# A change to a kernel

A Trainium2 kernel in Tile. Each change is traced through the code before it is run; then its result is given, and at the end why.

## The inputs

The reference program's inputs, by name, type and shape:

~~~text
x: float32 [64, 32, 256]
ctx_512: float32 [64, 257, 128]
L0_xattn_Wq: float32 [256, 1024]
L0_xattn_Wk: float32 [128, 1024]
L0_xattn_Wv: float32 [128, 1024]
L0_xattn_Wo: float32 [1024, 256]
L0_xattn_bo: float32 [256]
L0_attn_Wq: float32 [256, 256]
L0_attn_bq: float32 [256]
L0_attn_Wk: float32 [256, 256]
L0_attn_bk: float32 [256]
L0_attn_Wv: float32 [256, 256]
L0_attn_bv: float32 [256]
L0_attn_Wo: float32 [256, 256]
L0_attn_bo: float32 [256]
L0_attn_nrope_freq: float32 [1]
L0_ffn_Wr: float32 [8, 256]
L0_ffn_br: float32 [8]
L0_ffn_Wl1: float32 [8, 256, 1024]
L0_ffn_bl1: float32 [8, 1024]
L0_ffn_Wl2: float32 [8, 512, 256]
L0_ffn_bl2: float32 [8, 256]
L0_ffn_biases_N: float32 [8]
~~~

## The kernel

This version passes the check below. Parts that the changes do not touch are left out, as marked.

~~~python
import math
from contextlib import ExitStack
import concourse.bass as bass
import concourse.tile as tile
from concourse import mybir
from concourse.masks import make_identity
from concourse._compat import with_exitstack
FP = mybir.dt.float32
U32 = mybir.dt.uint32
AF = mybir.ActivationFunctionType
ALU = mybir.AluOpType
AX = mybir.AxisListType
PSUM = bass.MemoryType.PSUM
PE = mybir.EngineType.PE
SP = mybir.EngineType.SP
DVE = mybir.EngineType.DVE
ACT = mybir.EngineType.Activation
POOL = mybir.EngineType.Pool
P = 128
D = 256
TOK = 2048
NT = TOK // P
SEQ = 32
NB = 64
KVD = 128
M = 257
MC = 2
ML = MC * P
XH = 16
HD = 64
AH = 4
NE = 8
HID = 512
CAP = TOK
RW = D + NE + 1
NBK = (2 * TOK) // P + NE - 1
B1 = 4 * HID
W1LEN = B1 + 8
W2LEN = 5 * D
WBUF = 3
EARLY = 12
EARLY_TILE = 9
SURE = 34 - EARLY
MOST = NBK - EARLY
EPS = 1e-5
BASE = 10000.0
MIN_L = 1.0 - 17 / 100.0
SDT_L = (BASE - MIN_L * BASE) * 2.0
ANGLE = 2.0 * math.pi / (SEQ - 1)
QK_SCALE = HD**-0.5
# ... lines 51 to 75 left out
):
    nc = tc.nc
    ctx.enter_context(tc.manual_schedule(engines={SP, PE}))
    const = ctx.enter_context(tc.tile_pool(name="const", bufs=1))
    def load(dst, src):
        nc.sync.dma_start(out=dst, in_=src)
    def later(dst, src):
        nc.gpsimd.dma_start(out=dst, in_=src)
    ident = const.tile([P, P], FP, name="ident")
    make_identity(nc, ident)
    minus_half = const.tile([P, 1], FP, name="minus_half")
    nc.gpsimd.memset(minus_half, -0.5)
    zero = const.tile([P, 1], FP, name="zero")
    nc.gpsimd.memset(zero, 0.0)
    wv_sb = const.tile([P, XH * HD], FP, name="wv_sb")
    wo_sb = const.tile([P, XH // 2, D], FP, name="wo_sb")
    xbo_bc = const.tile([P, D], FP, name="xbo_bc")
    last_sb = const.tile([P, NB], FP, name="last_sb")
    awqkv_sb = const.tile([P, 2, 3 * D], FP, name="awqkv_sb")
    awo_sb = const.tile([P, 2, D], FP, name="awo_sb")
    abqkv_bc = const.tile([P, 3 * D], FP, name="abqkv_bc")
    abo_bc = const.tile([P, D], FP, name="abo_bc")
    wr_bc = const.tile([P, NE, D], FP, name="wr_bc")
    br_bc = const.tile([P, NE], FP, name="br_bc")
    bn_bc = const.tile([P, NE], FP, name="bn_bc")
    base = const.tile([P, 1], FP, name="base")
    cos = const.tile([P, 1, 16], FP, name="cos")
    sin = const.tile([P, 1, 16], FP, name="sin")
    def iota(shape, pattern, start, by_partition, name):
        it = const.tile([P] + shape, FP, name=name)
        nc.gpsimd.iota(
            it,
            pattern,
            base=start,
            channel_multiplier=by_partition,
            allow_small_or_imprecise_dtypes=True,
        )
        return it
# ... lines 114 to 116 left out
    seen = const.tile([P, NE], FP, name="seen")
    tbe = ctx.enter_context(tc.tile_pool(name="tbe", bufs=1, side="right"))
    q0 = ctx.enter_context(tc.tile_pool(name="q0", bufs=1, side="right"))
    xp_ = ctx.enter_context(tc.tile_pool(name="xs", bufs=6))
    scoring = ExitStack()
    ps_s = scoring.enter_context(tc.tile_pool(name="ps_s", bufs=2, space=PSUM, side="right"))
    kp = scoring.enter_context(tc.tile_pool(name="k", bufs=2, side="right"))
    qp = scoring.enter_context(tc.tile_pool(name="q", bufs=2, side="right"))
    pp = scoring.enter_context(tc.tile_pool(name="p", bufs=2, side="right"))
    wqk_sb = q0.tile([P, 2 * XH * HD + XH // 2 * KVD], FP, tag="big", name="wqk_sb")
    wq_sb = wqk_sb[:, : 2 * XH * HD].rearrange("p (c k) -> p c k", c=2)
    wk_sb = wqk_sb[:, 2 * XH * HD :].rearrange("p (c k) -> p c k", k=KVD)
    class Table:
        def __init__(self, pool, n, done, name):
            self.n = n
            self.done = None
            self.other = pool.tile([P, n], FP, name=f"{name}_other")
            nc.gpsimd.memset(self.other, 1.0)
            self.pieces = self.formed(pool, n, done, name)
        def formed(self, pool, n, done, name):
            def small(shape, what, dt=FP):
                return pool.tile([P] + shape, dt, name=f"{name}_{what}")
            def over_blocks(op, a, b, what):
                by = small([n, NE], what + "_by")
                nc.vector.tensor_tensor(by, a, b, op)
                total = small([n, 1], what)
                nc.vector.tensor_reduce(total, by, AX.X, ALU.add)
                return by, total
# ... lines 145 to 197 left out
            yield
            def differ(a, b, part):
                lo, hi = eb[:, a : b - 1, 0], eb[:, a + 1 : b, 0]
                dst = self.other[:, a + 1 : b]
                if part:
                    lo, hi = eb[:, a:b, 0], eb[:, a:b, 0]
                    lo = lo.rearrange("p (q j) -> p q j", j=part)[:, :, :-1]
                    hi = hi.rearrange("p (q j) -> p q j", j=part)[:, :, 1:]
                    dst = self.other[:, a:b].rearrange("p (q j) -> p q j", j=part)[:, :, 1:]
                nc.vector.tensor_tensor(dst, hi, lo, ALU.not_equal)
            if done:
# ... lines 209 to 219 left out
            )
            yield
            self.gate = small([n], "gate")
            self.to = small([n], "to", U32)
            self.valid = None
            if done:
                place = small([n], "place")
                nc.vector.tensor_scalar(place, start, row, None, ALU.add)
                self.valid = small([n], "valid")
                nc.vector.tensor_tensor(self.valid, place, many, ALU.is_lt)
                nc.vector.tensor_tensor(first, place, first, ALU.is_ge)
                nc.vector.tensor_tensor(self.valid, self.valid, first, ALU.mult)
                self.spare = small([n], "spare")
# ... lines 233 to 237 left out
            else:
                self.done = small([1, NE], "done")
                nc.vector.tensor_reduce(
                    self.done[:, 0, :], self.mine.rearrange("p b e -> p e b"), AX.X, ALU.add
                )
        def number(self, k, i, most):
            return nc.values_load(
                self.meta[0:1, k, i : i + 1],
                engines=[SP],
                min_val=0,
                max_val=most,
                skip_runtime_bounds_check_because="formed from counts that bound it",
            )
    attn = ExitStack()
    with attn:
        ps_g = attn.enter_context(tc.tile_pool(name="ps_g", bufs=4, space=PSUM))
        vp = attn.enter_context(tc.tile_pool(name="v", bufs=2))
        ptp = attn.enter_context(tc.tile_pool(name="pt", bufs=2))
        t2p = attn.enter_context(tc.tile_pool(name="t2", bufs=2))
        wk = attn.enter_context(tc.tile_pool(name="wk", bufs=2))
        w1 = attn.enter_context(tc.tile_pool(name="w1", bufs=1))
        sm = attn.enter_context(tc.tile_pool(name="sm", bufs=4))
        xs, kvs = {}, {}
        def load_x(t):
            xs[t] = xp_.tile([P, D], FP, tag="x", name=f"x{t}")
            load(xs[t], x[t * P : (t + 1) * P, :])
        def load_keys(t):
            kvT = kp.tile([P, Q4, M], FP, tag="kvT", name=f"kvT{t}")
            load(kvT, ctx_t[:, Q4 * t : Q4 * t + Q4, :])
            kvs[t] = [kvT, None]
        def load_values(t):
            kvA = vp.tile([P, Q4, MC, KVD], FP, tag="kvA", name=f"kvA{t}")
            load(kvA, ctx_a[:, Q4 * t : Q4 * t + Q4, :, :])
            kvs[t][1] = kvA
# ... lines 272 to 288 left out
        def gtile(shape, name):
            return ps_g.tile(shape, FP, tag="g", name=name)
        moments = {}
        def moments_of(t, name):
            st = sm.tile([P, 6], FP, tag="st", name=f"st{name}{t}")
            mv = sm.tile([P, 2], FP, tag="mv", name=f"mv{name}{t}")
            nc.vector.bn_stats(st, xs[t])
            nc.vector.bn_aggr(mv, st)
            ve = sm.tile([P, 1], FP, tag="ve", name=f"ve{name}{t}")
            nc.vector.tensor_scalar(ve, mv[:, 1:2], EPS, None, ALU.add)
            rstd = sm.tile([P, 1], FP, tag="rstd", name=f"rstd{name}{t}")
            nc.gpsimd.tensor_tensor(rstd, ve, minus_half, ALU.pow)
            moments[name, t] = mv, rstd
        def normed(t, name, xn=None):
            if (name, t) not in moments:
                moments_of(t, name)
            mv, rstd = moments.pop((name, t))
            if xn is None:
                xn = w1.tile([P, D], FP, tag="xn" + name, name=f"xn{name}{t}")
            nc.vector.tensor_scalar(xn, xs[t], mv[:, 0:1], rstd, ALU.subtract, ALU.mult)
            return xn
        def transposed(dst, src, n, name):
            pt = gtile([P, n, P], f"tr{name}")
            for k in range(n):
                nc.tensor.transpose(pt[:, k, :], src[:, k * P : (k + 1) * P], ident)
            nc.scalar.copy(dst, pt)
        xqT, q1, queries = {}, {}, {}
        normed_q = {}
        def q_norm(t):
            normed_q[t] = normed(t, "q")
        def q_turn(t):
            xqT[t] = q0.tile([P, 2, P], FP, tag="xqT", name=f"xqT{t}")
            transposed(xqT[t], normed_q.pop(t), 2, f"q{t}")
            q1[t] = q0.tile([P, XH // 2, P], FP, tag="q1", name=f"q1{t}")
            queries[t] = qp.tile([P, Q4, XH, SEQ], FP, tag="q", name=f"q{t}")
# ... lines 324 to 336 left out
        def q_products(t, half):
            pq = [gtile([P, 4, P], f"pk{t}_{half}_{r}") for r in range(2)]
            for i in range(4):
                c = 4 * half + i
                for r in range(2):
                    nc.tensor.matmul(
                        pq[r][:, i, :],
                        wk_sb[r * HD : (r + 1) * HD, c, :],
                        q1[t][r * HD : (r + 1) * HD, c, :],
                        start=True,
                        stop=True,
                    )
            return pq
        def q_copies(t, half, pq, both=False):
            for r in range(2):
                dst = queries[t].rearrange("p b (c r) n -> p r c b n", r=2)
                copy = nc.vector.tensor_copy if both and r else nc.scalar.copy
                copy(
                    dst[:, r, 4 * half : 4 * half + 4, :, :],
                    pq[r].rearrange("p c (b n) -> p c b n", n=SEQ),
                )
        def q_second(t, half, both=False):
            q_copies(t, half, q_products(t, half), both)
        probs, sums, turned, moved = {}, {}, {}, {}
        raw = {}
        def scores(s, half):
            products(s, half)
            exponentials(s, half)
        def products(s, half):
            t, b = divmod(s, Q4)
            if b == 0 and half == 0:
                probs[t] = pp.tile([P, Q4, Q4, M], FP, tag="pr", name=f"pr{t}")
                sums[t] = sm.tile([P, Q4, Q4], FP, tag="sums", name=f"sums{t}")
            if s % 2 == 0 and half == 0:
                turned[s // 2] = ptp.tile([P, Q4, 2, MC, P], FP, tag="pt", name=f"pt{s}")
            qb = queries[t][:, b, :, :].rearrange("p h n -> p (h n)")
            pss = ps_s.tile([P, 2, 512], FP, tag="s", name=f"s{s}_{half}")
            for i in range(2):
                g = 2 * half + i
                nc.tensor.matmul(
                    pss[:, i, :M], qb[:, g * P : (g + 1) * P], kvs[t][0][:, b, :],
                    start=True, stop=True,
                )
            nmx = sm.tile([P, 2], FP, tag="nmx", name=f"nmx{s}_{half}")
            nc.vector.tensor_reduce(nmx, pss[:, :, :M], AX.X, ALU.max, negate=True)
            raw[s, half] = pss, nmx
        def exponentials(s, half):
            t, b = divmod(s, Q4)
            pss, nmx = raw.pop((s, half))
            for i in range(2):
                g = 2 * half + i
                nc.scalar.activation(
                    probs[t][:, b, g, :], pss[:, i, :M], AF.Exp, bias=nmx[:, i : i + 1],
                    accum_out=sums[t][:, b, g : g + 1],
                )
        def turn(s, half):
            turn_one(s, half, 0)
            turn_one(s, half, 1)
        def turn_one(s, half, i):
            t, b = divmod(s, Q4)
            pt = turned[s // 2][:, :, s % 2].rearrange("p q c (g n) -> p g c q n", n=SEQ)
            g = 2 * half + i
            nc.vector.transpose(
                pt[:, g],
                probs[t][:, b, g, :ML].rearrange("p (c j k) -> p c j k", k=32, j=Q4),
            )
        def move(k, shared=False, apart=False):
            moved[k] = t2p.tile([P, Q4, 2, MC, P], FP, tag="t2", name=f"t2_{k}")
            src = turned.pop(k)
            left = []
            for q in range(Q4):
                for j in range(Q4):
                    ends_of = moved[k][j * 32 : (j + 1) * 32, q], src[q * 32 : (q + 1) * 32, j]
                    if apart and j == q:
                        left.append(ends_of)
                    else:
                        queue = nc.gpsimd if shared and j == q else nc.sync
                        queue.dma_start(out=ends_of[0], in_=ends_of[1])
            return left
        spread = [w1.tile([P, Q4 + 1, 32], FP, tag=f"spread{i}", name=f"spread{i}") for i in range(2)]
        for sp in spread:
            nc.gpsimd.memset(sp, 0.0)
        u_ring = [w1.tile([P, D], FP, tag=f"u{i}", name=f"u{i}") for i in range(3)]
        for u in u_ring:
            nc.gpsimd.memset(u, 0.0)
        ends, scales = {}, {}
        def ended(t):
            sp = spread[t % 2]
            inv = sp[:, Q4, : Q4 * Q4]
            nc.vector.reciprocal(inv, sums[t].rearrange("p b g -> p (b g)"))
            diag = bass.AP(
                tensor=sp.tensor, offset=sp.offset, ap=[list(sp.ap[0]), [36, Q4], [1, Q4]]
            )
            nc.vector.tensor_tensor(
                diag, probs[t][:, :, :, ML], inv.rearrange("p (b g) -> p b g", g=Q4), ALU.mult
            )
            ends[t] = wk.tile([P, Q4 + 1, SEQ], FP, tag="end", name=f"end{t}")
            nc.vector.transpose(ends[t], sp)
            load(inv_d[t].rearrange("h (k n) -> (h k) n", n=SEQ), ends[t][:, Q4, :])
        def load_scales(t, load=load):
            scales[t] = w1.tile([P, 2, XH * SEQ], FP, tag="scale", name=f"scale{t}")
            for r in range(2):
                load(
                    scales[t][r * HD : (r + 1) * HD],
                    inv_d[t]
                    .rearrange("(c r) x -> r c x", r=2)[r, :, : XH * SEQ]
                    .partition_broadcast(HD),
                )
        def load_last(t, load=load):
            for h4 in range(Q4):
                load(
                    u_ring[t % 3][h4 * 32 : h4 * 32 + 16, :],
                    u_last[h4, 16 * t : 16 * t + 16, :],
                )
        mixed = {}
        def mix(s):
            t, b = divmod(s, Q4)
            if b == 0:
                mixed[t] = w1.tile([P, XH, Q4, SEQ], FP, tag="cT", name=f"cT{t}")
            pa = gtile([P, XH * SEQ], f"pa{s}")
            for c in range(MC):
                nc.tensor.matmul(
                    pa,
                    kvs[t][1][:, b, c, :],
                    moved[s // 2][:, :, s % 2, c, :],
                    start=(c == 0),
                    stop=(c == MC - 1),
                )
            nc.scalar.copy(
                mixed[t][:, :, b, :].rearrange("p (g q) n -> p q g n", q=Q4),
                pa.rearrange("p (q g n) -> p q g n", q=Q4, n=SEQ),
            )
        values = {}
        def v_heads(t, par):
            v_scaled(t, par, v_products(t, par))
        def v_products(t, par):
            if par == 0:
                values[t] = w1.tile([P, XH // 2, P], FP, tag="vT", name=f"vT{t}")
            pv = gtile([P, Q4, P], f"pv{t}_{par}")
            for g in range(Q4):
                for r in range(2):
                    h = Q4 * g + 2 * par + r
                    nc.tensor.matmul(
                        pv[r * HD : (r + 1) * HD, g, :],
                        wv_sb[:, h * HD : (h + 1) * HD],
                        mixed[t][:, h, :, :].rearrange("p b n -> p (b n)"),
                        start=True,
                        stop=True,
                    )
            return pv
        def v_scaled(t, par, pv):
            nc.vector.tensor_tensor(
                values[t].rearrange("p (g c) (b n) -> p c g b n", c=2, n=SEQ)[:, par],
                pv.rearrange("p g (b n) -> p g b n", n=SEQ),
                scales[t][:, par, :].rearrange("p (b g n) -> p g b n", g=Q4, n=SEQ),
                ALU.mult,
            )
        def biased(t, name, bias):
            xb = wk.tile([P, D], FP, tag="xb", name=f"{name}xb{t}")
            nc.gpsimd.tensor_tensor(xb, xs[t], bias, ALU.add)
            return xb
        def x_out(t, xb=None):
            x_summed(t, x_products(t), xb or biased(t, "", xbo_bc))
        def x_products(t):
# ... lines 501 to 505 left out
            nc.tensor.matmul(
# ... lines 507 to 509 left out
                start=False,
                stop=True,
            )
            return po
        def x_summed(t, po, xb):
            nc.vector.tensor_tensor(xs[t], po, xb, ALU.add)
        diag = [w1.tile([P, AH, P], FP, tag=f"diag{i}", name=f"diag{i}") for i in range(2)]
        for d in diag:
            nc.gpsimd.memset(d, 0.0)
        sa = {}
        def a_norm(t):
            sa[t] = {"xn": normed(t, "s")}
        def a_turn(t):
            sa[t]["xT"] = w1.tile([P, 2, P], FP, tag="xaT", name=f"xaT{t}")
            transposed(sa[t]["xT"], sa[t]["xn"], 2, f"s{t}")
        def a_qkv(t):
            xaT = sa[t]["xT"]
            qkv = sa[t]["qkv"] = w1.tile([P, 3 * D], FP, tag="qkv", name=f"qkv{t}")
            for lo, hi in ((0, 512), (512, 768)):
                pq = gtile([P, hi - lo], f"pqkv{t}_{lo}")
                for k in range(2):
                    nc.tensor.matmul(
                        pq, xaT[:, k, :], awqkv_sb[:, k, lo:hi], start=(k == 0), stop=(k == 1)
                    )
                nc.vector.tensor_tensor(qkv[:, lo:hi], pq, abqkv_bc[:, lo:hi], ALU.add)
            heads = qkv[:, : 2 * D].rearrange("p (h d) -> p h d", d=HD)
            x1, x2 = heads[:, :, 32:48], heads[:, :, 48:64]
            cb, sb = cos.to_broadcast([P, 2 * AH, 16]), sin.to_broadcast([P, 2 * AH, 16])
            x1s = w1.tile([P, 2 * AH, 16], FP, tag="x1s", name=f"x1s{t}")
            x2s = w1.tile([P, 2 * AH, 16], FP, tag="x2s", name=f"x2s{t}")
            nc.gpsimd.tensor_tensor(x2s, x2, sb, ALU.mult)
            nc.gpsimd.tensor_tensor(x1s, x1, sb, ALU.mult)
            nc.gpsimd.tensor_tensor(x1, x1, cb, ALU.mult)
            nc.gpsimd.tensor_tensor(x2, x2, cb, ALU.mult)
            nc.gpsimd.tensor_tensor(x1, x1, x2s, ALU.subtract)
            nc.gpsimd.tensor_tensor(x2, x2, x1s, ALU.add)
        def a_heads(t):
            qkT = sa[t]["qkT"] = w1.tile([P, 4, P], FP, tag="qkT", name=f"qkT{t}")
            transposed(qkT, sa[t]["qkv"], 4, f"qk{t}")
        def a_scores(t):
            for _ in a_soft(t):
                pass
        def a_soft(t, among_scores=False):
            qkT = sa[t]["qkT"]
            pr = wk.tile([P, AH, SEQ], FP, tag="apr", name=f"apr{t}")
            nmx = sm.tile([P, 2, 2], FP, tag="amx", name=f"amx{t}")
            asum = sm.tile([P, AH, 1], FP, tag="asums", name=f"asums{t}")
            tiles = []
            if among_scores:
                both = ps_s.tile([P, 2, 512], FP, tag="s", name=f"pss{t}")
            for par in range(2):
                if among_scores:
                    pss = both[:, par, : 2 * SEQ].rearrange("p (h n) -> p h n", n=SEQ)
                else:
                    pss = gtile([P, 2, SEQ], f"pss{t}_{par}")
                tiles.append(pss)
                r = par * HD
                for hh in range(2):
                    for b in range(4):
                        nc.tensor.matmul(
                            pss[b * SEQ : (b + 1) * SEQ, hh, :],
                            qkT[r : r + HD, hh, b * SEQ : (b + 1) * SEQ],
                            qkT[r : r + HD, 2 + hh, b * SEQ : (b + 1) * SEQ],
                            start=True,
                            stop=True,
                        )
            yield
            for par in range(2):
                nc.vector.tensor_reduce(nmx[:, par, :], tiles[par], AX.X, ALU.max, negate=True)
            for par in range(2):
                for hh in range(2):
                    a = 2 * par + hh
                    nc.scalar.activation(
                        pr[:, a, :], tiles[par][:, hh, :], AF.Exp,
                        bias=nmx[:, par, hh : hh + 1], accum_out=asum[:, a, :],
                    )
            yield
            inv = sm.tile([P, AH, 1], FP, tag="ainv", name=f"ainv{t}")
            nc.vector.reciprocal(inv, asum)
            nc.vector.tensor_tensor(pr, pr, inv.to_broadcast([P, AH, SEQ]), ALU.mult)
            yield
            dg = diag[t % 2]
            for b in range(4):
                r = slice(b * SEQ, (b + 1) * SEQ)
                nc.vector.transpose(dg[r, :, r], pr[r, :, :])
        def a_mix(t):
            pot = gtile([P, 2, P], f"pot{t}")
            dg, qkv = diag[t % 2], sa[t]["qkv"]
            for h in range(AH):
                par, hh = h % 2, h // 2
                nc.tensor.matmul(
                    pot[par * HD : (par + 1) * HD, hh, :],
                    qkv[:, 2 * D + h * HD : 2 * D + (h + 1) * HD],
                    dg[:, par * 2 + hh, :],
                    start=True,
                    stop=True,
                )
            sa[t]["oT"] = w1.tile([P, 2, P], FP, tag="oT", name=f"oT{t}")
            nc.scalar.copy(sa[t]["oT"], pot)
        def a_out(t, xb=None):
            oT = sa[t]["oT"]
            if xb is None:
                xb = biased(t, "a", abo_bc)
            po = gtile([P, D], f"apo{t}")
            for k in range(2):
                nc.tensor.matmul(po, oT[:, k, :], awo_sb[:, k, :], start=(k == 0), stop=(k == 1))
            nc.vector.tensor_tensor(xs[t], po, xb, ALU.add)
        rt = {}
        def r_norm(t, store=True):
            if store:
                load(out[t * P : (t + 1) * P, :], xs[t])
            r_rows(t)
        def r_rows(t):
            xr = wk.tile([P, RW], FP, tag="xr", name=f"xr{t}")
            normed(t, "r", xr[:, 0:D])
            nc.gpsimd.tensor_copy(xr[:, RW - 1 : RW], token[:, t : t + 1])
            rt[t] = {"xr": xr}
        def r_choose(t):
            for _ in r_chosen(t):
                pass
        def r_chosen(t):
            xr = rt[t]["xr"]
            sc = sm.tile([P, NE], FP, tag="rsc", name=f"rsc{t}")
            for e in range(NE):
                part = w1.tile([P, D], FP, tag="part", name=f"part{t}_{e}")
                nc.vector.tensor_tensor_reduce(
                    part, xr[:, 0:D], wr_bc[:, e, :], 1.0, br_bc[:, e : e + 1],
                    ALU.mult, ALU.add, sc[:, e : e + 1],
                )
                yield
            nmx = sm.tile([P, 1], FP, tag="rnmx", name=f"rnmx{t}")
            nc.vector.tensor_reduce(nmx, sc, AX.X, ALU.max, negate=True)
            ex = sm.tile([P, NE], FP, tag="rex", name=f"rex{t}")
            nc.scalar.activation(ex, sc, AF.Exp, bias=nmx)
            sel = sm.tile([P, NE], FP, tag="rsel", name=f"rsel{t}")
            nc.vector.tensor_tensor(sel, sc, bn_bc, ALU.add)
            top = sm.tile([P, 8], FP, tag="rtop", name=f"rtop{t}")
            nc.vector.max(top, sel)
            yield
            idx = sm.tile([P, 8], U32, tag="ridx", name=f"ridx{t}")
            nc.vector.max_index(idx, top, sel)
            idf = sm.tile([P, 2, 1], FP, tag="ridf", name=f"ridf{t}")
            nc.vector.tensor_copy(idf[:, :, 0], idx[:, 0:2])
            yield
            two = rt[t]["two"] = sm.tile([P, 2, NE], FP, tag="rtwo", name=f"rtwo{t}")
            nc.vector.tensor_tensor(two, expert_id2, idf.to_broadcast([P, 2, NE]), ALU.is_equal)
            both = rt[t]["both"] = sm.tile([P, NE], FP, tag="rboth", name=f"rboth{t}")
            nc.vector.tensor_tensor(both, two[:, 0, :], two[:, 1, :], ALU.add)
            yield
            nc.vector.tensor_tensor(ex, ex, both, ALU.mult)
            tot = sm.tile([P, 1], FP, tag="rtot", name=f"rtot{t}")
            nc.vector.tensor_reduce(tot, ex, AX.X, ALU.add)
            yield
            inv = sm.tile([P, 1], FP, tag="rinv", name=f"rinv{t}")
            nc.vector.reciprocal(inv, tot)
            nc.vector.tensor_scalar(xr[:, D : D + NE], ex, inv, None, ALU.mult)
        def r_place(t):
            for _ in r_placed(t):
                pass
        def r_placed(t):
            xr, two, both = rt[t]["xr"], rt[t]["two"], rt[t]["both"]
            pk = gtile([P, NE], f"pkk{t}")
            nc.tensor.matmul(pk, before, both, start=True, stop=False)
            nc.tensor.matmul(pk, ones, seen, start=False, stop=True)
            yield
            at = sm.tile([P, 1, NE], FP, tag="rat", name=f"rat{t}")
            nc.vector.tensor_tensor(at[:, 0, :], pk, region[:, 0, :], ALU.add)
            nc.vector.tensor_tensor(seen, seen, both, ALU.add)
            nc.vector.tensor_tensor(two, two, at.to_broadcast([P, 2, NE]), ALU.mult)
            yield
            slot = sm.tile([P, 2], FP, tag="rslot", name=f"rslot{t}")
            nc.vector.tensor_reduce(slot, two, AX.X, ALU.add)
            slots = sm.tile([P, 2], U32, tag="rslots", name=f"rslots{t}")
            nc.vector.tensor_copy(slots, slot)
            yield
            for k in range(2):
                nc.gpsimd.indirect_dma_start(
                    out=routed[:, :],
                    out_offset=bass.IndirectOffsetOnAxis(ap=slots[:, k : k + 1], axis=0),
                    in_=xr,
                    in_offset=None,
                )
            rt.pop(t), sa.pop(t)
        def constants():
            ones = const.tile([P, P], FP, name="ones")
            nc.gpsimd.memset(ones, 1.0)
            before = iota([P], [[1, P]], 0, -1, "before")
            region = iota([1, NE], [[0, 1], [CAP, NE]], 0, 0, "region")
            expert_id2 = iota([2, NE], [[0, 2], [1, NE]], 0, 0, "expert_id2")
            upto = iota([NE, NE], [[1, NE], [-1, NE]], 0, 0, "upto")
            blk = iota([NBK, NE], [[1, NBK], [0, NE]], 0, 0, "blk")
            blk_expert = iota([NBK, NE], [[0, NBK], [1, NE]], 0, 0, "blk_expert")
            blk1 = iota([NBK, 1], [[1, NBK], [0, 1]], 0, 0, "blk1")
            row = iota([1], [[0, 1]], 0, 1, "row")
            minus_spare = iota([1], [[0, 1]], -TOK, -1, "minus_spare")
            token = iota([NT], [[P, NT]], 0, 1, "token")
            nc.gpsimd.memset(seen, 0.0)
            nc.gpsimd.memset(none, 0.0)
            return ones, before, region, expert_id2, upto, blk, blk_expert, blk1, row, minus_spare, token
        def compared():
            nc.vector.tensor_scalar(before, before, 0.0, None, ALU.is_gt)
            nc.vector.tensor_scalar(upto, upto, 0.0, None, ALU.is_ge)
        def rope_table():
            rp = attn.enter_context(tc.tile_pool(name="rope", bufs=1))
            pos = rp.tile([P, 1], FP, name="pos")
            for s in range(P // SEQ):
                nc.gpsimd.iota(
                    pos[s * SEQ : (s + 1) * SEQ, :],
                    [[0, 1]],
                    base=0,
                    channel_multiplier=1,
                    allow_small_or_imprecise_dtypes=True,
                )
            expo = rp.tile([P, 16], FP, name="expo")
            nc.gpsimd.iota(
                expo, [[-1, 16]], base=0, channel_multiplier=0, allow_small_or_imprecise_dtypes=True
            )
            expo16 = rp.tile([P, 16], FP, name="expo16")
            nc.vector.tensor_scalar(expo16, expo, 1.0 / 16.0, None, ALU.mult)
            sig = rp.tile([P, 1], FP, name="sig")
            nc.scalar.activation(sig, base, AF.Exp, bias=zero, scale=-1.0)
            nc.vector.tensor_scalar(sig, sig, 1.0, None, ALU.add)
            nc.vector.reciprocal(sig, sig)
            base2 = rp.tile([P, 1], FP, name="base2")
            nc.vector.tensor_scalar(base2, sig, SDT_L, MIN_L * BASE, ALU.mult, ALU.add)
            base16 = rp.tile([P, 16], FP, name="base16")
            nc.vector.tensor_copy(base16, base2.to_broadcast([P, 16]))
            inv_freq = rp.tile([P, 16], FP, name="inv_freq")
            nc.gpsimd.tensor_tensor(inv_freq, base16, expo16, ALU.pow)
            yield
            ang = rp.tile([P, 16], FP, name="ang")
            nc.vector.tensor_scalar(ang, inv_freq, pos, ANGLE, ALU.mult, ALU.mult)
            s4 = rp.tile([P, 16], FP, name="s4")
            c4 = rp.tile([P, 16], FP, name="c4")
            nc.vector.tensor_scalar(ang, ang, 0.25, None, ALU.mult)
            sq = rp.tile([P, 16], FP, name="sq")
            nc.vector.tensor_mul(sq, ang, ang)
            both = ((s4, 15), (c4, 14))
            for dst, n in both:
                nc.vector.tensor_scalar(dst, sq, -1.0 / (n * (n - 1)), None, ALU.mult)
            for k in range(2, 14, 2):
                if k % 4 == 2:
                    yield
                for dst, n in both:
                    nc.vector.scalar_tensor_tensor(dst, dst, 1.0, sq, ALU.add, ALU.mult)
                for dst, n in both:
                    m = n - k
                    nc.vector.tensor_scalar(dst, dst, -1.0 / (m * (m - 1)), None, ALU.mult)
            yield
            for dst, n in both:
                nc.vector.tensor_scalar(dst, dst, 1.0, None, ALU.add)
            nc.vector.tensor_mul(s4, s4, ang)
            s2 = rp.tile([P, 16], FP, name="s2")
            c2 = rp.tile([P, 16], FP, name="c2")
# ... lines 764 to 770 left out
        def last_values():
            pvl = gtile([P, XH // 2, NB], "pvl")
            for c in range(XH // 2):
                nc.tensor.matmul(
                    pvl[:, c, :], wv_sb[:, c * P : (c + 1) * P], last_sb, start=True, stop=True
                )
            last["v"] = w1.tile([P, XH // 2, NB], FP, tag="vT", name="vl")
            nc.scalar.copy(last["v"], pvl)
        def last_outs(g2):
            pu = [gtile([P, 2, D], f"pu{g2}_{r}") for r in range(2)]
            for i in range(2):
                for par in range(2):
                    c = 2 * (2 * g2 + i) + par
                    for r in range(2):
                        nc.tensor.matmul(
                            pu[r][par * NB : (par + 1) * NB, i, :],
                            last["v"][r * HD : (r + 1) * HD, c, :],
                            wo_sb[r * HD : (r + 1) * HD, c, :],
                            start=True,
                            stop=True,
                        )
            for r in range(2):
                us = w1.tile([P, 2, D], FP, tag=("qkv", "qkT")[r], name=f"us{g2}_{r}")
                (nc.scalar.copy if r else nc.vector.tensor_copy)(us, pu[r])
                for par in range(2):
                    nc.gpsimd.dma_start(
                        out=u_last[2 * par + r].rearrange("(s g) d -> s g d", g=Q4)[
                            :, 2 * g2 : 2 * g2 + 2, :
# ... lines 799 to 801 left out
        def late_weights():
            nc.scalar.dma_start(out=awo_sb, in_=awo.rearrange("(c p) k -> p c k", p=P))
            nc.scalar.dma_start(out=abo_bc, in_=abo.partition_broadcast(P))
            nc.scalar.dma_start(out=wr_bc, in_=wr.partition_broadcast(P))
            nc.scalar.dma_start(out=br_bc, in_=br.partition_broadcast(P))
            nc.scalar.dma_start(out=bn_bc, in_=bias_n.partition_broadcast(P))
        def scaled_weights():
            nc.scalar.mul(awqkv_sb[:, :, :D], awqkv_sb[:, :, :D], QK_SCALE)
            nc.scalar.mul(abqkv_bc[:, :D], abqkv_bc[:, :D], QK_SCALE)
        none = const.tile([P, 1, RW], FP, name="none")
        def fills():
            rows = routed.rearrange("(e c) w -> c e w", c=CAP)[:P]
            later(rows, none.to_broadcast([P, NE, RW]))
            later(out[TOK : TOK + P, :], none[:, 0, :D])
        NS = 4 * NT
        def has(t):
            return 0 <= t < NT
        with tc.manual_schedule(engines={DVE, ACT, POOL}):
            rope = rope_table()
            q_norm(0)
            next(rope)
            warm = gtile([P, Q4, P], "warm")
            for i in range(24):
# ... lines 825 to 829 left out
            (ones, before, region, expert_id2, upto, blk, blk_expert, blk1, row, minus_spare,
             token) = constants()
            q_second(0, 0, True)
            q_second(0, 1, True)
            scores(0, 0)
            q_turn(1)
# ... lines 836 to 847 left out
            q_norm(2)
            move(0, True)
            next(rope)
            last_values()
            scores(2, 1)
            turn(2, 0)
            next(rope)
            q_second(1, 1)
            scores(3, 0)
            turn(2, 1)
            next(rope)
            last_outs(0)
            scores(3, 1)
            turn(3, 0)
            next(rope)
            ended(0)
            scores(4, 0)
            turn(3, 1)
            move(1, True)
            load_values(1)
            q_turn(2)
# ... lines 869 to 889 left out
            turn(5, 1)
            move(2, True)
            mix(2)
            mix(3)
# ... lines 894 to 911 left out
        class Block:
            def __init__(self, table, i, buffer, psum):
                self.table, self.i, self.buffer, self.psum = table, i, buffer, psum
                self.place = None
                self.name = f"{len(made)}"
                made.append(self)
            def gathered(self, into=None):
                if into is None:
                    into = xp.tile([P, RW], FP, tag="xg", bufs=EARLY - 4, name=f"xg{self.name}")
                self.xg = into
                at = self.table.number(0, self.i, NE * CAP - P)
                load(self.xg, routed[bass.ds(at, P), :])
            def weights(self, k):
                if k == 0:
                    self.which = self.table.number(1, self.i, NE - 1)
                    self.fresh = self.table.number(2, self.i, 1)
                nc.sync.dma_start(
                    out=buffers[self.buffer][k],
                    in_=(wall1, wall2)[k][bass.ds(self.which * P, P), :],
                    cond=self.fresh > 0,
                )
            def bank(self, shape, tag, name):
                if self.psum is None:
                    return gtile(shape, f"{name}{self.name}")
                return self.psum.tile(
                    shape, FP, tag=tag, bufs=2 if tag == "y" else 1, name=f"{name}{self.name}"
                )
            def part(self, pool, shape, tag, lo, bufs=None):
                if self.place is not None:
                    a = self.place[:, lo : lo + math.prod(shape)]
                    return a.rearrange("p (j n) -> p j n", n=shape[1]) if len(shape) > 1 else a
                return pools[pool].tile([P] + shape, FP, tag=tag, bufs=bufs, name=f"{tag}{self.name}")
            def prepared(self):
                pt = self.bank([P, 2, P], "y", "pxT")
                for k in range(2):
                    nc.tensor.transpose(pt[:, k, :], self.xg[:, k * P : (k + 1) * P], ident)
                self.xT = self.part("xp", [2, P], "bxT", 0)
                nc.scalar.copy(self.xT, pt)
            def gated(self):
                tb, i, xg = self.table, self.i, self.xg
                gates = self.part("xp", [NE], "gates", 6 * D)
                nc.vector.tensor_tensor(gates, xg[:, D : D + NE], tb.mine[:, i, :], ALU.mult)
                nc.vector.tensor_reduce(tb.gate[:, i : i + 1], gates, AX.X, ALU.add)
                if tb.valid is None:
                    nc.vector.tensor_copy(tb.to[:, i : i + 1], xg[:, RW - 1 : RW])
                else:
                    nc.vector.scalar_tensor_tensor(
                        tb.to[:, i : i + 1], xg[:, RW - 1 : RW], tb.valid[:, i : i + 1],
                        tb.spare[:, i : i + 1], ALU.mult, ALU.add,
                    )
            def first_products(self, half):
                w = buffers[self.buffer][0]
                self.h = self.bank([P, 4, P], "ab"[half], f"p{half}_")
                for j in range(4):
                    for k in range(2):
                        lo = k * 2 * HID + (half * 4 + j) * P
                        nc.tensor.matmul(
                            self.h[:, j, :], w[:, lo : lo + P], self.xT[:, k, :],
                            start=(k == 0), stop=(k == 1),
                        )
            def activated(self, half):
                w = buffers[self.buffer][0]
                if half == 0:
                    self.sa = self.part("gp", [4, P], "sa", D)
                    for j in range(4):
                        nc.scalar.activation(
                            self.sa[:, j, :], self.h[:, j, :], AF.Silu,
                            bias=w[:, B1 + j : B1 + j + 1],
                        )
                else:
                    self.g = self.part("gp", [4, P], "g", 3 * D)
                    for j in range(4):
                        nc.vector.scalar_tensor_tensor(
                            self.g[:, j, :], self.h[:, j, :], w[:, B1 + 4 + j : B1 + 5 + j],
                            self.sa[:, j, :], ALU.add, ALU.mult,
                        )
                    self.gated()
            def hidden(self, half):
                self.first_products(half)
                self.activated(half)
            def second_products(self):
                w = buffers[self.buffer][1]
                self.py = self.bank([P, D], "y", "py")
                for j in range(4):
                    nc.tensor.matmul(
                        self.py, self.g[:, j, :], w[:, j * D : (j + 1) * D],
                        start=(j == 0), stop=(j == 3),
                    )
            def scattered(self):
                tb, i, w = self.table, self.i, buffers[self.buffer][1]
                y = self.part("gp", [D], "y", 5 * D, bufs=4)
                nc.vector.tensor_scalar(
                    y, w[:, 4 * D : 5 * D], tb.gate[:, i : i + 1], None, ALU.mult
# ... lines 1005 to 1007 left out
                )
                nc.gpsimd.indirect_dma_start(
                    out=out[:, :],
                    out_offset=bass.IndirectOffsetOnAxis(ap=tb.to[:, i : i + 1], axis=0),
# ... lines 1012 to 1015 left out
            def combined(self):
                self.second_products()
                self.scattered()
        def first_expert(early):
            for _ in early.pieces:
                pass
            both = q0.tile([P, W1LEN + W2LEN], FP, tag="big", name="wbuf0")
            buffers.append((both[:, :W1LEN], both[:, W1LEN:]))
            order = ((0, 0), (0, 1), (1, 0), (2, 0), (0, 2), (1, 1), (2, 1), (0, 3), (1, 2))
            order += ((2, 2), (1, 3), (2, 3))
            blocks = [Block(early, q * (EARLY // WBUF) + j, q, None) for q, j in order]
            rows = q0.tile([P, 3, RW], FP, tag="q1", name="rows")
            blocks[0].gathered(q0.tile([P, RW], FP, tag="xqT", name="row0"))
# ... lines 1029 to 1033 left out
        def tile_of(T):
            z, a, o, n = T - 3, T - 2, T - 1, T + 1
            s = Q4 * T
            def do(step, t, *more):
                return step(t, *more) if has(t) else None
            def step(pieces, k=1):
                for _ in range(k):
                    if pieces:
                        next(pieces, None)
            def table():
                if begun:
                    step(begun[0].pieces)
            do(load_scales, o)
            do(load_last, o)
            lone = T == NT - 1
            if lone:
                block, follower = first_blocks[:2]
                block.place = qp.tile([P, Q4, XH, SEQ], FP, tag="q", name="place0").rearrange(
                    "p b h n -> p (b h n)"
                )
            do(load_keys, n)
            do(load_x, T + 2)
            if T == 2:
                q_norm(n)
            scores(s, 0)
            do(a_out, z)
            do(q_turn, n)
            while held:
                step(held.pop())
            if lone:
                block.prepared()
            turn_one(s, 0, 0)
            table()
            turn_one(s, 0, 1)
            if has(z):
                load(out[z * P : (z + 1) * P, :], xs[z])
            products(s, 1)
            do(a_turn, a)
            exponentials(s, 1)
            do(moments_of, z, "r")
            turn_one(s, 1, 0)
            table()
            mix(s - 3)
            do(r_rows, z)
# ... lines 1078 to 1111 left out
            if lone:
                block.second_products()
            soft = a_soft(a, True)
            step(soft)
            step(choice, 2)
# ... lines 1117 to 1131 left out
            do(load_values, n)
            if T == NT - 2:
                first_blocks.extend(first_expert(begun[0]))
            xb = biased(o, "", xbo_bc)
# ... lines 1136 to 1148 left out
            scores(s + 3, 1)
            place = do(r_placed, z)
            step(place)
            po = x_products(o)
            turn_one(s + 3, 0, 0)
            step(place)
            turn_one(s + 3, 0, 1)
            step(place)
            turn_one(s + 3, 1, 0)
            table()
            turn_one(s + 3, 1, 1)
            if T < NT - 2:
                step(place)
            else:
                held.append(place)
            ended(T)
            left = move(s // 2 + 1, False, lone)
            do(q_norm, n + 1)
            x_summed(o, po, xb)
            mix(s)
            a_norm(o)
            for dst, src in left:
                later(dst, src)
            if T == EARLY_TILE + 3:
                begun.append(Table(tbe, EARLY, None, "te"))
        begun, first_blocks, held = [], [], []
        ctx.enter_context(tc.manual_schedule(engines={DVE, ACT, POOL}))
        for T in range(2, NT):
            tile_of(T)
        early = begun[0]
        scoring.close()
        soon = ExitStack()
        with_tables = soon.enter_context(tc.tile_pool(name="tb", bufs=1, side="right"))
        wp = soon.enter_context(tc.tile_pool(name="w", bufs=1, side="right", reuse_waits="tile"))
        xp = soon.enter_context(tc.tile_pool(name="xp", bufs=3, side="right", reuse_waits="tile"))
        gp = soon.enter_context(tc.tile_pool(name="gp", bufs=2, side="right", reuse_waits="tile"))
        ps_e = soon.enter_context(tc.tile_pool(name="ps_e", bufs=1, space=PSUM, side="right"))
        buffers += [
            (
                wp.tile([P, W1LEN], FP, name=f"w1buf{i}"),
                wp.tile([P, W2LEN], FP, name=f"w2buf{i}"),
# ... lines 1190 to 1192 left out
        def steps(todo, k):
            def follower(k):
                return next((c for c in todo[k + 1 :] if c.buffer == todo[k].buffer), None)
            begin = k
            todo[k].prepared()
            yield k
            while k < len(todo):
                todo[k].hidden(0)
                yield k
                todo[k].hidden(1)
                if k + 1 < len(todo):
                    todo[k + 1].prepared()
                after = follower(k)
                if after:
                    if after.table.done is None:
                        after.gathered()
                    after.weights(0)
                yield k
                if k > begin:
                    todo[k - 1].combined()
                    before_it = follower(k - 1)
                    if before_it:
                        before_it.weights(1)
                    yield k
                k += 1
        pools.update(xp=xp, gp=gp)
        L = NT - 1
        xb = biased(L - 2, "a", abo_bc)
        next(held.pop(), None)
        load_scales(L, later)
        load_last(L, later)
        for b in first_blocks[1:]:
            b.psum = ps_e
        for b in first_blocks[2:4]:
            b.weights(0)
            b.weights(1)
        for b in first_blocks[4:]:
            b.gathered()
        pieces = steps(first_blocks, 1)
        final = Table(with_tables, MOST, early, "tf")
        def fill(n=1):
            for _ in range(n):
                next(pieces, None)
        def step(of, n=1):
            for _ in range(n):
                next(of, None)
        fill(2)
        a_turn(L - 1)
        fill()
        a_qkv(L - 1)
        a_out(L - 2, xb)
        mix(NS - 3)
        r_norm(L - 2, False)
        choice = r_chosen(L - 2)
        step(choice)
        fill()
        step(choice, 2)
        mix(NS - 2)
        step(choice)
        mix(NS - 1)
        a_heads(L - 1)
        step(choice)
        fill()
# ... lines 1256 to 1293 left out
        step(soft)
        place = r_placed(L - 1)
        step(place)
        step(soft)
        step(place, 9)
        step(soft, 9)
        fill()
# ... lines 1301 to 1319 left out
        for k, _ in enumerate(final.pieces):
            if k in (3, 6, 9):
                fill()
        for t in range(L - 2, NT):
            later(out[t * P : (t + 1) * P, :], xs[t])
    with soon:
        wp2 = ctx.enter_context(tc.tile_pool(name="w2", bufs=1, reuse_waits="tile"))
        ps_f = ctx.enter_context(tc.tile_pool(name="ps_f", bufs=1, space=PSUM))
        buffers += [
            (
                wp2.tile([P, W1LEN], FP, name=f"w1buf{WBUF + i}"),
                wp2.tile([P, W2LEN], FP, name=f"w2buf{WBUF + i}"),
# ... lines 1332 to 1347 left out
        sure[0].weights(1)
        next(pieces)
        next(pieces)
        for b in sure[1:WBUF]:
            b.gathered()
        sure[1].weights(0)
        sure[1].weights(1)
        for _ in range(3):
            next(pieces)
        sure[2].weights(0)
        sure[2].weights(1)
        while next(pieces) < EARLY - 2:
            pass
        first_blocks += sure
        loaded, used = False, None
        for k in pieces:
            if k == EARLY + 2 and not loaded:
                loaded = True
                for b in rest[:WBUF]:
                    b.weights(0)
                    b.weights(1)
            if k == EARLY + SURE - 4 and used is None:
                used = nc.values_load(
                    final.used[0:1, 0:1],
# ... lines 1372 to 1399 left out
def kernel(**inputs):
# ... lines 1401 to 1405 left out
    def by_row(name, n):
        w = a[f"L0_ffn_{name}"].reshape(NE, n, P, -1)
        return w.transpose(0, 2, 1, 3).reshape(NE * P, -1)
# ... lines 1409 to 1433 left out
    for name, v in laid.items():
        v = np.ascontiguousarray(v)
        arrays[f"in_{name}"] = v
        args.append(
            nc.dram_tensor(
# ... lines 1439 to 1441 left out
    args.append(nc.dram_tensor("out_x", (TOK + P, D), FP, kind="ExternalOutput").ap())
# ... lines 1443 to 1447 left out
~~~

## The check

Each version is built for the chip and then run in the instruction-level simulator with its race detector on. The run must end, and the outputs must be finite and agree with the reference within bounds. A version can fail by a data race, a semaphore race, a deadlock, NaN or inf, wrong values, a read of memory that it has not written, or a refusal by the build. The simulator fills memory that was never written with NaN and refuses most reads of bytes that still belong to an earlier tile. Tile gives a tile its slot at its first write; tiles of one tag take their slots in the order in which the code first writes them, while other ready work may be reordered; a deadlock over slots is found when the kernel is built.

## Change 1, to the kernel above

~~~diff
--- before.py
+++ after.py
@@ -637,10 +637,6 @@
                     ALU.mult, ALU.add, sc[:, e : e + 1],
                 )
                 yield
-            nmx = sm.tile([P, 1], FP, tag="rnmx", name=f"rnmx{t}")
-            nc.vector.tensor_reduce(nmx, sc, AX.X, ALU.max, negate=True)
-            ex = sm.tile([P, NE], FP, tag="rex", name=f"rex{t}")
-            nc.scalar.activation(ex, sc, AF.Exp, bias=nmx)
             sel = sm.tile([P, NE], FP, tag="rsel", name=f"rsel{t}")
             nc.vector.tensor_tensor(sel, sc, bn_bc, ALU.add)
             top = sm.tile([P, 8], FP, tag="rtop", name=f"rtop{t}")
@@ -656,13 +652,17 @@
             both = rt[t]["both"] = sm.tile([P, NE], FP, tag="rboth", name=f"rboth{t}")
             nc.vector.tensor_tensor(both, two[:, 0, :], two[:, 1, :], ALU.add)
             yield
-            nc.vector.tensor_tensor(ex, ex, both, ALU.mult)
-            tot = sm.tile([P, 1], FP, tag="rtot", name=f"rtot{t}")
-            nc.vector.tensor_reduce(tot, ex, AX.X, ALU.add)
-            yield
-            inv = sm.tile([P, 1], FP, tag="rinv", name=f"rinv{t}")
-            nc.vector.reciprocal(inv, tot)
-            nc.vector.tensor_scalar(xr[:, D : D + NE], ex, inv, None, ALU.mult)
+            held_back = sm.tile([P, NE], FP, tag="rhalf", name=f"rhalf{t}")
+            half = sm.tile([P, 1], FP, tag="rsum", name=f"rsum{t}")
+            nc.vector.tensor_tensor_reduce(
+                held_back, sc, both, -0.5, 0.0, ALU.mult, ALU.add, half
+            )
+            yield
+            ex = sm.tile([P, NE], FP, tag="rex", name=f"rex{t}")
+            nc.scalar.activation(ex, sc, AF.Tanh, bias=half)
+            yield
+            nc.vector.tensor_scalar(ex, ex, 0.5, 0.5, ALU.mult, ALU.add)
+            nc.vector.tensor_tensor(xr[:, D : D + NE], ex, both, ALU.mult)
         def r_place(t):
             for _ in r_placed(t):
                 pass
@@ -683,6 +683,8 @@
             nc.vector.tensor_copy(slots, slot)
             yield
             for k in range(2):
+                if k:
+                    yield
                 nc.gpsimd.indirect_dma_start(
                     out=routed[:, :],
                     out_offset=bass.IndirectOffsetOnAxis(ap=slots[:, k : k + 1], axis=0),
@@ -971,7 +973,22 @@
                         )
             def activated(self, half):
                 w = buffers[self.buffer][0]
-                if half == 0:
+                if half == 0 and self.place is not None:
+                    self.sa = self.part("gp", [4, P], "sa", D)
+                    b = self.part("gp", [4], "hb", 7 * D)
+                    nc.gpsimd.tensor_scalar(b, w[:, B1 : B1 + 4], 0.5, None, ALU.mult)
+                    for j in range(4):
+                        nc.scalar.activation(
+                            self.sa[:, j, :], self.h[:, j, :], AF.Tanh,
+                            bias=b[:, j : j + 1], scale=0.5,
+                        )
+                    nc.vector.tensor_scalar(self.sa, self.sa, 0.5, 0.5, ALU.mult, ALU.add)
+                    for j in range(4):
+                        nc.vector.scalar_tensor_tensor(
+                            self.sa[:, j, :], self.h[:, j, :], w[:, B1 + j : B1 + j + 1],
+                            self.sa[:, j, :], ALU.add, ALU.mult,
+                        )
+                elif half == 0:
                     self.sa = self.part("gp", [4, P], "sa", D)
                     for j in range(4):
                         nc.scalar.activation(
@@ -1059,7 +1076,7 @@
             do(a_out, z)
             do(q_turn, n)
             while held:
-                step(held.pop())
+                step(held.pop(), 2)
             if lone:
                 block.prepared()
             turn_one(s, 0, 0)
@@ -1167,6 +1184,8 @@
             x_summed(o, po, xb)
             mix(s)
             a_norm(o)
+            if T < NT - 2:
+                step(place)
             for dst, src in left:
                 later(dst, src)
             if T == EARLY_TILE + 3:
@@ -1218,7 +1237,8 @@
         pools.update(xp=xp, gp=gp)
         L = NT - 1
         xb = biased(L - 2, "a", abo_bc)
-        next(held.pop(), None)
+        held = held.pop()
+        next(held, None)
         load_scales(L, later)
         load_last(L, later)
         for b in first_blocks[1:]:
~~~

### Trace

1. The hunks, in order.
 - `r_chosen`: the `rnmx`/`rex` max and Exp go. New `sm` tags are `rhalf` [P,8] and `rsum` [P,1]. `rex` now holds a Tanh. Tags `rnmx`, `rtot` and `rinv` vanish.
 - `r_placed`: a `yield` is put between the two indirect DMAs into `routed`.
 - `activated`: for a block with `place`, Silu becomes Tanh, with new bytes at `7 * D` of `place`.
 - `tile_of`, start: `step(held.pop(), 2)`.
 - `tile_of`, end: an extra `step(place)` when `T < NT - 2`.
 - Tail: `held = held.pop()` then `next(held, None)`.

2. Router arithmetic. With chosen scores a and b, `both` is 1 on those two, so `half` = -0.5(a+b). The operand order matches the kept call: scale, initial value, two ops, accumulator. Tanh(sc + half) gives tanh((a-b)/2) for a. The line `nc.vector.tensor_scalar(ex, ex, 0.5, 0.5, ALU.mult, ALU.add)` makes it sigmoid(a-b), which equals e^a/(e^a+e^b). The other six entries are finite and are multiplied by 0 in `both`. The max subtraction is not needed, since tanh saturates. Value and bounds agree with the old softmax over two.

3. Operands there. `sc`, `both`, `held_back` and `half` are SBUF [P,8] and [P,1] in fp32. `half` is written by the accumulator before the activation reads it as bias, and Tile orders that edge. The Trainium skill (ScalarE: Activation LUTs) lists tanh in the exp set, so Tanh is a legal function. `sm` grows by 4 bufs of small tags and loses three tags, so space is no question.

4. Does the changed yield count break the steppers of `r_chosen`? Old yields: 8 in the loop, then 4 after `top`, `idf`, `both` and `tot`: 12 yields, 13 segments. New yields: 8, then `top`, `idf`, `both`, `half`, `ex`: 13 yields, 14 segments. The gates are now written in segment 14. The calls that drain `choice` in `tile_of` and in the tail are partly left out, so whether 14 steps are given cannot be settled from print. No finding is based on this.

5. The `place` block. `place0` is [P, 4*16*32] = 2048 floats = 8*D. Parts: `bxT` 0..256, `sa` 256..768, `g` 768..1280, `y` 1280..1536, gates 1536..1544. The new `hb` is 1792..1796, inside and disjoint. For x = h + bias, Tanh(0.5h + 0.5bias) then 0.5t + 0.5 is sigmoid(x), and `ALU.add, ALU.mult` gives (h+bias)*sigmoid(x), which is Silu.

6. Legality in that block. `nc.gpsimd.tensor_scalar` reads weights in SBUF and writes SBUF, with no PSUM. The VectorE step has one PSUM tensor, `self.h[:, j, :]`, with `sa` in SBUF, within the limit of one PSUM tensor input. The in-place `sa` reads and writes element for element at identical addresses. `h` now keeps its bank until four VectorE reads finish; these follow ScalarE's Tanh, whose inputs are ready from PE and Pool, so no printed line closes a cycle.

7. `r_placed` count. Before: matmuls | `at` | `slots` | both DMAs: 4 segments. After: matmuls | `at` | `slots` | DMA k=0 | DMA k=1 plus `rt.pop(t), sa.pop(t)`: 5 segments.
 - T = 3, z = 0: `step(place)` after `r_placed`, one after `turn_one(s + 3, 0, 0)`, one after the next turn, one in `if T < NT - 2`, and the new one after `a_norm(o)`. That is 5, complete.
 - T = 8, z = 5: the same 5.
 - T = 2, z = -1: `do` returns None and `step` skips it.
 - T = 14, z = 11: three steps, then `held.append(place)`. At T = 15 `step(held.pop(), 2)` runs segments 4 and 5, complete.
 - T = 15, z = 12: three steps, then `held.append(place)`. No later `tile_of` exists, so the tail must run two segments.

8. Tail for tile 12. Changed lines: `held = held.pop()` and `next(held, None)`. This single call runs segment 4, the scatter with `slots[:, 0:1]`, and stops at `if k: yield`. Is there a second advance? `held` is now a generator bound to that name, and no later printed line uses it. The diff adds no other line after this hunk. Unchanged omitted lines come from a version where `held` was an emptied list, where `next(held, ...)` would have been an error. `place` is rebound to `r_placed(L - 1)`, and the helper `step(of, n)` takes whatever generator is passed; nothing printed passes `held`. So the scatter with `slots[:, 1:2]` of tile 12 is never emitted.

9. Consequence. Segment 2 has already run `nc.vector.tensor_tensor(seen, seen, both, ALU.add)`, so counts include tile 12's 128 second choices and later tiles take slots past them. Those 128 rows of `routed` are left as holes inside the counted ranges.
 - Do the fills cover them? `rows = routed.rearrange("(e c) w -> c e w", c=CAP)[:P]` zeros only the first 128 rows of each expert. With 2*2048 selections over 8 experts, tile 12's slots lie near 12*32 = 384 per expert if balanced, beyond 128. Nothing printed writes those rows.
 - Does anyone read them? The early table was made at T = `EARLY_TILE + 3` = 12, after z = 9, so it stops short of tile 12. The final table with `done=early` covers the rest, and `load(self.xg, routed[bass.ds(at, P), :])` takes these rows with features, gates and token.

10. Form of the failure. The unwritten DRAM rows hold NaN in the simulator. `prepared` feeds `xg` into `nc.tensor.transpose`, so, if a transpose spreads it, NaN meets every output of that transpose, and `gated` also forms the destination index from the NaN token. Tile orders existing accesses only, so no wait can stand in for a missing scatter. A race is not needed for the fault.

11. Other effects: `rt.pop`/`sa.pop` of tile 12 is skipped, which leaves dictionary entries only. Splitting the two scatters at other tiles keeps `xr` alive a little longer: tile 11's second scatter is emitted at the head of T = 15, before `r_rows(12)` takes an `xr` slot from two. That closes.

12. Weighing. The arithmetic in both Tanh rewrites is right, and the riskier stepping in the loop balances. The tail is short by one step on every schedule: one scatter is absent, its rows are read by final blocks, and they hold never-written bytes. The forecast is that NaN appears on the way; a report as a read of unwritten memory is the nearest alternative, with plain wrong values next if those rows happened to be initialised.

Verdict before the run: it produces NaN or inf (chance of passing: 4 in 100).

### Result

The version produced NaN or inf.

~~~text
NonfiniteError: routed_87 has 1590 nan elements, 4.6875%
~~~

## Trying a fix

Step 8 found it: the tail advances tile 12's `held` once. A 128 by 265 gather from `routed` has 33920 elements; 1590 is 4.6875% of them, six whole rows, so scatter `k=1` is absent. It needs a second advance, placed before the printed `b.gathered()` calls.

~~~diff
--- before.py
+++ after.py
@@ -1242,4 +1242,5 @@
         load_scales(L, later)
         load_last(L, later)
+        next(held, None)
         for b in first_blocks[1:]:
             b.psum = ps_e
~~~

The second `next(held, None)` emits the scatter of `slots[:, 1:2]` and the two pops, so all five segments of tile 12 run and its counted rows are written. It adds no tile, and the scatters stay apart as intended. Its Pool DMA now follows `load_scales` and `load_last`, whose inputs come from earlier code, so a cycle is unlikely. The remaining risk is a step count in left-out lines, likely for tile 13 or for the longer `r_chosen`. Chance of passing: 88 in 100.

The patched version passed the check.

The pass confirms that one more advance of `held` in the tail closes the fault. The other hunks passed together with it, and no run tested one of them alone. The patched version was not run on a chip. The patch cures the fault: it emits the missing scatter, adds no wait of its own, and gives up no part of the change. No other printed place lacks a step. The forecast's doubts about left-out step counts were guesses, and the pass answers them.

## Why change 1 failed

The rule comes from the code, namely Python generator stepping: a `next` runs a generator only to its following `yield`, and what stands behind that is not emitted until someone advances it again. Tile orders only accesses that exist. Before the change no yield stood between the two scatters, so the tail's single `next` emitted both.

A chip would be harmed: those rows would hold whatever DRAM held, and tokens would lose their second expert (not run).

The trace in hindsight. The forecast was right. Steps 7 and 8 decided it, and both hold. The count of `r_chosen` in step 4 rechecks: 12 yields became 13. Step 10 says "NaN meets every output of that transpose"; that is wrong for this run, whose message stops at `routed`, before the transpose. Step 4 rested on left-out stepping of `choice`; the patched version settles it, since it keeps the same yields and passes. Step 9's reading by the final table rests partly on left-out lines of `formed`; six missing rows in one 128-row read agrees with it.

To carry over. When a yield is added inside a generator that is stepped by hand, count segments against steps at every caller, including a last instance that is handed to a tail which calls `next` once.
